# A change to a kernel

A Trainium2 kernel in Tile. Each change is traced through the code before it is run; then its result is given, and at the end why.

## The inputs

The reference program's inputs, by name, type and shape:

~~~text
x: float32 [4, 1024, 256]
cond_1024: float32 [4, 256]
ctx_1024: float32 [4, 77, 256]
L0_xcond_w_ada: float32 [256, 2304]
L0_xcond_b_ada: float32 [2304]
L0_xcond_w_qkv: float32 [256, 768]
L0_xcond_b_qkv: float32 [768]
L0_xcond_w_so: float32 [256, 256]
L0_xcond_b_so: float32 [256]
L0_xcond_w_q: float32 [256, 256]
L0_xcond_b_q: float32 [256]
L0_xcond_w_kv: float32 [256, 512]
L0_xcond_b_kv: float32 [512]
L0_xcond_w_co: float32 [256, 256]
L0_xcond_b_co: float32 [256]
L0_xcond_w_m1: float32 [256, 2048]
L0_xcond_b_m1: float32 [2048]
L0_xcond_w_m2: float32 [1024, 256]
L0_xcond_b_m2: float32 [256]
L1_xcond_ln_gamma: float32 [256]
L1_xcond_ln_beta: float32 [256]
L1_xcond_Wq: float32 [256, 256]
L1_xcond_Wk: float32 [256, 256]
L1_xcond_Wv: float32 [256, 256]
L1_xcond_router_W: float32 [768, 3]
L1_xcond_router_b: float32 [3]
L1_xcond_e_w1: float32 [3, 768, 512]
L1_xcond_e_b1: float32 [3, 512]
L1_xcond_e_w2: float32 [3, 512, 256]
L1_xcond_e_b2: float32 [3, 256]
L1_xcond_gate_w1: float32 [768, 256]
L1_xcond_gate_b1: float32 [256]
L1_xcond_gate_w2: float32 [256, 256]
L1_xcond_gate_b2: float32 [256]
L1_xcond_out_w: float32 [256, 256]
L1_xcond_out_b: float32 [256]
~~~

## The kernel

This version passes the check below. Parts that the changes do not touch are left out, as marked.

~~~python
from contextlib import ExitStack
import concourse.bass as bass
import concourse.tile as tile
from concourse import mybir
from concourse.masks import make_identity
from concourse._compat import with_exitstack
F16 = mybir.dt.float16
F32 = mybir.dt.float32
AF = mybir.ActivationFunctionType
ALU = mybir.AluOpType
AX = mybir.AxisListType
P = 128
C = 256
B = 4
L = 1024
LC = 77
H = 16
D = 16
V1 = D + 1
HID = 1024
E = 3
RH = 512
NEV = E * RH + C + E
NJ = (E * RH + C) // P
SENT = -3.0e38
MS = 1.0 / 64.0
NG = 8
DBG = None
MARKS = None
AHEAD = {}
HTAG = ""
# ... lines 32 to 41 stand in the diff
    thread = ["a"]
    class Urgent:
        def __init__(self, engine, name):
            self.engine, self.name = engine, name
        def __getattr__(self, op):
            f = getattr(self.engine, op)
            def issue(*args, **kw):
                ahead = AHEAD.get((thread[0], self.name), 0)
# ... lines 50 to 56 left out
    sp = nc.sync
    PSUM = bass.MemoryType.PSUM
    x_in, cond, ctxt = a["x"], a["cond_1024"], a["ctx_1024"]
    w0 = {k[len("L0_xcond_"):]: v for k, v in a.items() if k.startswith("L0_xcond_")}
    w1 = {k[len("L1_xcond_"):]: v for k, v in a.items() if k.startswith("L1_xcond_")}
    cp = ctx.enter_context(tc.tile_pool(name="cp", bufs=1))
    wp = ctx.enter_context(tc.tile_pool(name="wp", bufs=2))
    dram = ctx.enter_context(tc.tile_pool(name="dram", bufs=2, space=bass.MemoryType.DRAM))
    pp = ctx.enter_context(tc.tile_pool(name="pp", bufs=2, space=PSUM))
    def const(shape, dt, name):
        return cp.tile(shape, dt, tag=name, name=name)
    def mark(label):
        if MARKS is not None:
            MARKS.append((label, len(nc.cur_bb.bb.instructions)))
    uid = [0]
    def work(shape, dt, tag, bufs=None):
        uid[0] += 1
        return wp.tile(shape, dt, tag=tag, name=f"{tag}_{uid[0]}", bufs=bufs)
# ... lines 75 to 88 stand in the diff
        return psum(tag, PSB[tag])
    def kview(w):
        return w.rearrange("(k p) n -> p k n", p=P)
    def mm3(dst, pairs, bias=None):
        seq = []
        for lh, ll, rh, rl in pairs:
            seq += [(lh, rh), (lh, rl), (ll, rh)]
        if bias is not None:
# ... lines 97 to 99 left out
    def mm32(dst, pairs):
        for i, (l, r) in enumerate(pairs):
            pe.matmul(dst, l, r, start=(i == 0), stop=(i == len(pairs) - 1))
    def raw(shape):
        n = 1
        for s in shape[1:]:
            n *= s
        assert n <= 512
        t = work([P, 512], F32, "th", bufs=WB["th"])
        v = t[: shape[0], :n]
        if len(shape) == 3:
            v = v.rearrange("p (a b) -> p a b", a=shape[1])
        elif len(shape) == 4:
            v = v.rearrange("p (a b c) -> p a b c", a=shape[1], b=shape[2])
        return v
    def split(hi, lo, src, scale=1.0):
        act.activation(hi, src, AF.Copy, scale=scale)
        dve.scalar_tensor_tensor(lo, src, scale, hi, op0=ALU.mult, op1=ALU.subtract)
    def load_split(hi, lo, src, scale=1.0):
# ... lines 119 to 121 left out
    id32 = const([P, P], F32, "id32")
    make_identity(nc, id32)
    id16 = const([P, P], F16, "id16")
    dve.tensor_copy(id16, id32)
    mhalf = const([P, 4], F32, "mhalf")
    pool.memset(mhalf, -0.5)
    ones2 = const([2, P], F16, "ones2")
    pool.memset(ones2, 1.0)
    vecs = [
# ... lines 131 to 173 stand in the diff
        for j in range(4):
            which, half = j // 2, j % 2
# ... lines 176 to 189 stand in the diff
            g = work([P, C], F32, f"g{s}", bufs=1)
            sp.dma_start(g, gd[s, b].partition_broadcast(P))
            gate_cache[(s, b)] = g
        return gate_cache[(s, b)]
    def mod_cols(s, b):
        return [(modT[:, s, 1, h, b:b + 1], modT[:, s, 0, h, b:b + 1]) for h in range(2)]
    W = {}
    def weight(name, src, kt, n, step, scale=1.0):
        hi, lo = const([P, kt, n], F16, name + "_h"), const([P, kt, n], F16, name + "_l")
        v = kview(src)
        for i in range(0, n, step):
            load_split(hi[:, :, i:i + step], lo[:, :, i:i + step], v[:, :, i:i + step], scale)
        W[name] = (hi, lo)
    brow = const([2, 6, C], F16, "brow")
    def bias_row(i, src_ap, scale=1.0):
        r = work([P, C], F32, "tg", bufs=1)[:1]
        act.activation(r, src_ap, AF.Copy, scale=scale)
        act.activation(brow[0:1, i, :], r, AF.Copy)
# ... lines 208 to 215 stand in the diff
    kst = const([P, 8, 512], F16, "kst")
    qcs = const([P, 8, 512], F16, "qcs")
    pool.memset(kst, 1.0 / MS)
    NVX = 4
    vxs = []
    for i in range(NVX):
        v = const([P, H * V1 + D], F32, f"vx{i}")
# ... lines 223 to 225 left out
    for i in range(2):
        pc = const([P, NCH * P], F32, f"pc{i}")
        pool.memset(pc[:, HC:], 0.0)
        pcs.append(pc)
    w3s = []
    for i in range(2):
        t3 = const([P, 2, 2 * P], F16, f"w3_{i}")
# ... lines 233 to 262 stand in the diff
        count[name] += 1
        return r
    EV1 = 3 * LC - P + 2
    xt = {}
# ... lines 267 to 276 left out
    def ln_a(th, tiles, eps):
# ... lines 278 to 285 left out
        rs2 = work([P, 2], F32, "rs2" + th, bufs=2)
        pool.tensor_tensor(rs2[:, :n], rs[:, :n], mhalf[:, :n], op=ALU.pow)
        nb = work([P, 2], F32, "nb" + th, bufs=2)
        dve.scalar_tensor_tensor(nb[:, :n], mv[:, :n, 0], -1.0, rs2[:, :n], op0=ALU.mult, op1=ALU.mult)
        r = []
        for i, x in enumerate(tiles):
            xn = work([P, C], F32, "xn" + th, bufs=WB["xn" + th])
# ... lines 293 to 300 stand in the diff
                pe.transpose(tv[:, h, i * P:(i + 1) * P], xn[:, h * P:(h + 1) * P], id32)
        for h in range(2):
            h32 = work([P, C], F32, "h32" + th, bufs=2)
            act.activation(h32, tv[:, h, :], AF.Identity, scale=ab[h][0], bias=ab[h][1])
            dve.tensor_copy(hT[:, 0, h, off:off + C], h32)
            pool.tensor_sub(hT[:, 1, h, off:off + C], h32, hT[:, 0, h, off:off + C])
    def hl(hT, sl):
        return [(hT[:, 0, kt, sl], hT[:, 1, kt, sl]) for kt in range(2)]
    def feat_mm(dst, w, c0, hT, sl):
        wh, wl = w
        mm3(dst, [(wh[:, kt, c0:c0 + P], wl[:, kt, c0:c0 + P], hh, hlo) for kt, (hh, hlo) in enumerate(hl(hT, sl))])
    def tok_mm(dst, hls, w, c0, n, bias=None):
# ... lines 313 to 322 stand in the diff
        return f
    def stack(dst, f, parts):
        uid[0] += 1
        fd = dram.tile([2, C, 512], F16, tag="fd", name=f"fd_{uid[0]}", bufs=4)
        for i in range(2):
            sp.dma_start(fd[i].rearrange("(j p) t -> p j t", p=P), f[i])
        for i, which in enumerate(parts):
# ... lines 330 to 337 stand in the diff
        act.activation(dst[:, 0], tv, AF.Copy)
        dve.tensor_sub(dst[:, 1], tv, dst[:, 0])
    def residual(th, x, t, g):
        y = work([P, C], F32, "res" + th, bufs=1)
        dve.tensor_mul(y, t, g)
        pool.tensor_add(x, x, y)
    def self_attention(gr):
        b = gr // 2
        t0 = 4 * (gr % 2)
        for w in range(4):
            x = work([P, C], F32, "x", bufs=14)
            r0 = 64 + P * (t0 + w)
            if r0 + P <= L:
                sp.dma_start(x, x_in[b, r0:r0 + P, :])
            else:
                sp.dma_start(x[:64], x_in[b, r0:L, :])
                sp.dma_start(x[64:], x_in[b, 0:64, :])
            xt[(gr, w)] = x
# ... lines 356 to 362 stand in the diff
            weight("qkv", w0["w_qkv"], 2, 768, 256)
        kf = fm_split(C, W["qkv"], "b_k", hT)
        stack(kst, kf, (0, 1, 0))
        qf = fm_split(0, W["qkv"], "b_qs", hT)
        stack(qst, qf, (0, 0, 1))
        vx = []
        for i in range(2):
            t = ps_a()
# ... lines 371 to 380 left out
        for w in range(4):
            for j in range(2):
                ts = [ps_s(), ps_s()]
                for i in range(8):
                    p0, s = 64 * (i % 2), 4 * j + i // 2
# ... lines 386 to 411 left out
        g0 = gate(0, b)
        yield
        oes, ons = {}, {}
        for step in range(6):
            if step < 4:
                w = step
                po = ps_a()
                for j in range(2):
                    ts = [ps_s(), ps_s()]
                    for i in range(8):
                        p0, s = 64 * (i % 2), 4 * j + i // 2
# ... lines 423 to 425 left out
                    for k in range(2):
                        pt = work([P, 512], F32, "pt", bufs=WB["pt"])
                        act.activation(pt, ts[k], AF.Exp, scale=0.25)
                        for i in range(4):
                            hd = 8 * j + 2 * i + k
# ... lines 431 to 435 left out
            if 0 <= step - 1 < 4:
                w = step - 1
                oe = oes.pop(w)
                t = ps_t()
                for j in range(4):
                    pe.transpose(t[:, j * P:(j + 1) * P], oe[:, j * P:(j + 1) * P], id32)
                tv = t.rearrange("p (j k i e) -> p j i k e", j=2, k=2, e=32)
                rc = work([P, 2, 4, 2], F32, "rc", bufs=2)
                ons[w] = work([P, C], F32, "on", bufs=WB["on"])
                ov = ons[w].rearrange("p (j i k d) -> p j i k d", j=2, k=2, d=D)
                for j in range(2):
                    dve.reciprocal(rc[:, j], tv[:, j, :, :, D])
                    dve.tensor_tensor(ov[:, j], tv[:, j, :, :, :D],
                                      rc[:, j].unsqueeze(3).broadcast_to([P, 4, 2, D]), op=ALU.mult)
            if 0 <= step - 2 < 4:
                w = step - 2
                oT = work([P, 2, 2, P], F16, "oT", bufs=2)
                to_features(ons.pop(w), oT)
                t = ps_a()
                tok_mm(t[:, :C], hl(oT, slice(0, P)), W["so"], 0, C, bias=0)
                residual("a", X[w], t[:, :C], g0)
                dbg("x1", gr, w, X[w])
            yield
    def cross_attention(gr):
        b = gr // 2
# ... lines 461 to 476 stand in the diff
            bias_row(1, row_of(w0["b_co"]))
        kcs, vcs, g1 = kcs_of(b), vcs_of(b), gate(1, b)
        yield
        pcq, ons = {}, {}
        for n in range(9):
            if n < 8:
# ... lines 483 to 489 stand in the diff
                              kcs[p0:p0 + 48, s, :], start=True, stop=True)
                sv = sc.rearrange("p (h k n) -> p h k n", k=2, n=LC)
                for k in range(2):
                    act.activation(sv[:, :, k, :], ts[k][:, :4 * LC].rearrange("p (h n) -> p h n", n=LC), AF.Copy)
                ta = work([P, 8, 8], F32, "ta", bufs=2)
                tb = work([P, 8, 8], F32, "tb", bufs=2)
                heads = [sc[:, i * LC:(i + 1) * LC] for i in range(8)]
# ... lines 497 to 507 left out
                act.activation(pc[:, :HC], pc[:, :HC], AF.Exp, scale=0.25)
                dve.scalar_tensor_tensor(pc[:, :HC], sc, SENT, pc[:, :HC], op0=ALU.is_equal, op1=ALU.mult)
                pcq[n] = pc
            if n >= 1:
                w, hf = (n - 1) // 2, (n - 1) % 2
                pc = pcq.pop(n - 1)
# ... lines 514 to 537 stand in the diff
                dve.tensor_tensor(on[:, hf * P:(hf + 1) * P].rearrange("p (h d) -> p h d", d=D), tv[:, :, :D],
# ... lines 539 to 650 stand in the diff
            for i in range(0, RH, C):
                r.append((w1["e_w1"][e][:, i:i + C], w1["e_b1"][e][i:i + C], e * RH + i, C))
        r.append((w1["gate_w1"], w1["gate_b1"], E * RH, C))
        r.append((w1["router_W"], w1["router_b"], E * RH + C, E))
        return r
    def l1_weights():
        hi, lo = const([P, 2, NJ * P], F16, "w1_h"), const([P, 2, NJ * P], F16, "w1_l")
        for src, _, c0, n in ev_chunks()[:-1]:
# ... lines 659 to 683 stand in the diff
                mm32(t[:LC, :n], [(vT[kt][:, b * LC:(b + 1) * LC], r[:, kt, :]) for kt in range(2)])
# ... lines 685 to 690 stand in the diff
        ob = work([P, C], F32, "y", bufs=WB["y"])[:1]
        sp.dma_start(ob, w1["out_b"].unsqueeze(0))
        hi, lo = const([P, E, 4, C], F16, "w2_h"), const([P, E, 4, C], F16, "w2_l")
        for e in range(E):
            r = [raw([P, 2, C]) for _ in range(2)]
            for k in range(2):
                sp.dma_start(r[k], kview(w1["e_w2"][e])[:, 2 * k:2 * k + 2, :])
            e2 = [work([P, 512], F32, "c32", bufs=WB["c32"]) for _ in range(2)]
            for h in range(2):
                t = ps_t()
                for k in range(4):
                    pe.transpose(t[:, k * P:(k + 1) * P], r[k // 2][:, k % 2, h * P:(h + 1) * P], id32)
                act.activation(e2[h], t, AF.Copy)
            for k in range(4):
                t = ps_m()
                mm32(t[:, :C], [(e2[h][:, k * P:(k + 1) * P], ow[:, h, :]) for h in range(2)])
                act.activation(hi[:, e, k, :], t[:, :C], AF.Copy, scale=0.25)
                dve.scalar_tensor_tensor(lo[:, e, k, :], t[:, :C], 0.25, hi[:, e, k, :],
# ... lines 709 to 715 stand in the diff
    def down(acc, u, wts, first, last, bias):
        seq = []
        for i in range(2):
            tl = slice(i * P, (i + 1) * P)
            d = acc[:, i * C:(i + 1) * C]
            for k in range(2):
                rh, rl = wts[k]
                seq += [(d, u[:, 0, k, tl], rh), (d, u[:, 0, k, tl], rl), (d, u[:, 1, k, tl], rh)]
        if last:
            seq += [(acc[:, i * C:(i + 1) * C], ones2, bias) for i in range(2)]
        for q, (d, l, r) in enumerate(seq):
            pe.matmul(d, l, r, start=(first and q == 0), stop=(last and q == len(seq) - 1), skip_group_check=True)
    def halves(s32):
        u = work([P, 2, 2, C], F16, "u", bufs=WB["u"])
        sv = s32.rearrange("p (k n) -> p k n", k=2)
        act.activation(u[:, 0], sv, AF.Copy)
        pool.tensor_sub(u[:, 1], sv, u[:, 0])
        return u
# ... lines 734 to 740 stand in the diff
    def ff_front(h):
        xns = ln_a("t", pair(h), 1e-6)
        yield
        hM[h] = work([P, 2, 2, C], F16, "hB", bufs=1)
        ln_b("t", xns, mod_cols(2, h // 4), hM[h], 0)
        yield
    def ff_body(h):
        hT = hM.pop(h)
        acc = ps_acc()
        wh, wl = W["m2"]
        g2 = gate(2, h // 4)
        for jp in range(4):
            c32 = work([P, 512], F32, "c32", bufs=WB["c32"])
            th = work([P, 512], F32, "th", bufs=WB["th"])
# ... lines 755 to 762 left out
                dve.scalar_tensor_tensor(c32[:, sl], t[:, C:], col("b_m1", 8 + j), c32[:, sl],
                                         op0=ALU.add, op1=ALU.mult)
# ... lines 765 to 768 left out
            if jp < 3:
                yield
        for i, x in enumerate(pair(h)):
            residual("t", x, acc[:, i * C:(i + 1) * C], g2)
            dbg("x3", h // 2, 2 * (h % 2) + i, x)
        yield
    brg = const([2, C], F16, "brg")
    def second_setup():
# ... lines 777 to 783 stand in the diff
        sp.dma_start(brg[1:2, :], lo)
    def second_front(h):
        b = h // 4
        ab, ev = a_of(b), ev_of(b)
        xns = ln_a("t", pair(h), 1e-5)
        yield
        hT = work([P, 2, 2, C], F16, "hC", bufs=2)
        ln_b("t", xns, [(col("gamma", i), col("beta", i)) for i in range(2)], hT, 0)
        yield
        t = ps_t("t")
        for i in range(2):
            mm3(t[:, i * LC:(i + 1) * LC],
                [(hh, hlo, ab[:, 0, kt, :], ab[:, 1, kt, :])
                 for kt, (hh, hlo) in enumerate(hl(hT, slice(i * P, (i + 1) * P)))])
        tv = t[:, :2 * LC].rearrange("p (i k) -> p i k", i=2)
        mx = work([P, 2], F32, "mx", bufs=2)
        dve.tensor_reduce(mx, tv, AX.X, ALU.max, negate=True)
# ... lines 801 to 810 left out
        for i in range(2):
            dve.tensor_scalar_mul(w3[:, i, 0:LC], ew[:, i, :], ri[:, i:i + 1])
            dve.scalar_tensor_tensor(w3[:, i, 2 * LC:3 * LC], ew[:, i, :], ri[:, i:i + 1], w3[:, i, 0:LC],
                                     op0=ALU.mult, op1=ALU.subtract)
        dve.tensor_copy(w3[:, :, LC:2 * LC], w3[:, :, 0:LC])
        yield
        t = ps_t("t", F16, 1024)
        tv = t[:, :512].rearrange("p (k n) -> p k n", k=2)
        for i in range(2):
            for k in range(2):
                pe.transpose(tv[:, k, i * P:(i + 1) * P], w3[:, i, k * P:(k + 1) * P], id16)
        wT = work([P, 2, C], F16, "wT", bufs=2)
        act.activation(wT, tv, AF.Copy)
        yield
        rh, rl = sA["r"]
        t = ps_t("t")
        for i in range(2):
            tl = slice(i * P, (i + 1) * P)
            seq = []
            for kt, (hh, hlo) in enumerate(hl(hT, tl)):
                seq += [(hh, rh[:, kt, :]), (hh, rl[:, kt, :]), (hlo, rh[:, kt, :])]
            seq.append((wT[:, 0, tl], ev[:, 0, NJ * P:]))
# ... lines 833 to 835 left out
        tv = t[:, :2 * E].rearrange("p (i e) -> p i e", i=2)
        rm = work([P, 2], F32, "rm", bufs=2)
        dve.tensor_reduce(rm, tv, AX.X, ALU.max, negate=True)
# ... lines 839 to 848 left out
    def second_body(h):
        hT, wT, ev, pr = hL.pop(h)
        X = pair(h)
# ... lines 852 to 854 left out
        for e in range(E + 1):
            acc = ps_acc("al")
            nj = 2 if e < E else 1
            for jp in range(nj):
                t = ps_m("pl")
                for k in range(2):
                    c0 = e * RH + (2 * jp + k) * P
                    cs = slice(c0, c0 + P)
# ... lines 863 to 869 left out
                th = work([P, 512], F32, "th", bufs=WB["th"])
# ... lines 871 to 878 left out
                down(acc, u, wts, jp == 0, jp == nj - 1, brow[:, 3 + e, :] if e < E else brg)
                if jp == 0 and e < E:
                    yield
            for i in range(2):
                d = acc[:, i * C:(i + 1) * C]
                if e == 0:
                    act.activation(ys[i], d, AF.Copy, scale=pr[:, i, 0:1])
                elif e < E:
                    dve.scalar_tensor_tensor(ys[i], d, pr[:, i, e:e + 1], ys[i], op0=ALU.mult, op1=ALU.add)
                else:
                    tg = work([P, C], F32, "tg", bufs=1)
                    act.activation(tg, d, AF.Tanh, scale=0.5)
                    dve.scalar_tensor_tensor(ys[i], tg, 1.0, ys[i], op0=ALU.add, op1=ALU.mult)
                    pool.tensor_add(ys[i], ys[i], X[i])
                    if DBG is None:
                        store(h // 2, 2 * (h % 2) + i, ys[i])
            yield
    live, nstep = {}, {}
    NEEDS = {
        ("S", 1): lambda i: [("S", i - 1, 8)],
        ("X", 0): lambda i: [("S", i, 8)],
# ... lines 900 to 906 left out
    def step(kind, i):
        n = NG if kind in "SX" else 2 * NG
        if 0 <= i < n:
            k = nstep.get((kind, i), -1) + 1
            for other, j, least in NEEDS.get((kind, k), lambda i: [])(i):
                assert j < 0 or nstep.get((other, j), -1) >= least, (kind, i, k, other, j, least)
        if not 0 <= i < n:
            return []
        if (kind, i) not in live:
            live[(kind, i)] = STAGE[kind](i)
        nstep[(kind, i)] = nstep.get((kind, i), -1) + 1
        return [(f"{kind}{i}.{nstep[(kind, i)]}", live[(kind, i)])]
    STAGE = {"S": self_attention, "X": cross_attention, "M": ff_body, "L": second_body, "f": ff_front,
# ... lines 920 to 935 stand in the diff
            for c in PLAN_T:
                if c == "f" and h < 0:
# ... lines 938 to 943 stand in the diff
            for i, (label, g) in enumerate(plan):
                steps.append(((i + 0.5) / len(plan), k, label, g))
        steps.sort(key=lambda v: v[:2])
        for _, k, label, g in steps:
            mark(label)
            thread[0] = "at"[k]
            next(g)
# ... lines 951 to 959 left out
def build(nc, inputs):
    import numpy as _np
    arrays, args = {}, {}
    for name in _INS:
        v = _np.ascontiguousarray(inputs[name])
        arrays[f"in_{name}_dram"] = v
        args[name] = nc.dram_tensor(f"in_{name}_dram", v.shape, mybir.dt.from_np(v.dtype), kind="ExternalInput").ap()
# ... lines 967 to 977 left out
~~~

## The check

Each version is built for the chip and then run in the instruction-level simulator with its race detector on. The run must end, and the outputs must be finite and agree with the reference within bounds. A version can fail by a data race, a semaphore race, a deadlock, NaN or inf, wrong values, a read of memory that it has not written, or a refusal by the build. The simulator fills memory that was never written with NaN and refuses most reads of bytes that still belong to an earlier tile. Tile gives a tile its slot at its first write; tiles of one tag take their slots in the order in which the code first writes them, while other ready work may be reordered; a deadlock over slots is found when the kernel is built.

## Change 1, to the kernel above

~~~diff
--- before.py
+++ after.py
@@ -32,10 +32,18 @@
 PLAN_A = "S X S X S X S X S X S X S X S X S X Xn Xn S S Xn Xn".split()
 PLAN_T = "M r M r M r M L L f s L f L s L L L".split()
 WB = {"hA": 1, "fm": 3, "xna": 2, "xnt": 2, "u": 2, "y": 2, "th": 4, "c32": 2, "pt": 2, "oe": 2, "on": 2}
-TAG = {"pl": "pm", "pf": "pm", "al": "acc"}
+TAG = {"px": "pa", "pl": "pm", "pf": "pm", "al": "acc"}
 PSB = {"pa": 4, "pm": 2, "acc": 2}
 NCH = 5
 HC = 8 * LC
+def heads_of(c):
+    return P * c // LC, min((P * c + P - 1) // LC, 7)
+VOFF, NV = [], 0
+for _ in range(2):
+    VOFF.append([])
+    for _c in range(NCH):
+        VOFF[-1].append(NV)
+        NV += (heads_of(_c)[1] - heads_of(_c)[0] + 1) * V1
 @with_exitstack
 def pixart_kernel(ctx: ExitStack, tc: tile.TileContext, a: dict, out: bass.AP):
     nc = tc.nc
@@ -75,14 +83,18 @@
     def psum(tag, bufs, shape=(P, 512), dt=F32):
         uid[0] += 1
         return pp.tile(list(shape), dt, tag=tag, name=f"{tag}_{uid[0]}", bufs=bufs)
-    def ps_a():
-        return psum("pa", PSB["pa"])
+    def ps_a(tag="pa"):
+        tag = TAG.get(tag, tag)
+        return psum(tag, PSB[tag])
+    def ps_x():
+        return ps_a("px")
     ps_s = ps_a
     def ps_m(tag="pm"):
         tag = TAG.get(tag, tag)
         return psum(tag, PSB[tag])
     def ps_t(th="a", dt=F32, n=512):
-        tag = "pa" if th == "a" else TAG.get("pf", "pf")
+        tag = {"a": "pa", "x": "px", "t": "pf"}[th]
+        tag = TAG.get(tag, tag)
         return psum(tag, PSB[tag], (P, n), dt)
     def ps_acc(tag="acc"):
         tag = TAG.get(tag, tag)
@@ -131,43 +143,41 @@
         ("b_ada", w0["b_ada"], 18), ("b_k", w0["b_qkv"][C:2 * C], 2), ("b_qs", w0["b_qkv"][0:C], 2),
         ("b_v", w0["b_qkv"][2 * C:3 * C], 2), ("b_q", w0["b_q"], 2), ("b_kc", w0["b_kv"][0:C], 2),
         ("b_m1", w0["b_m1"], 16), ("gamma", w1["ln_gamma"], 2), ("beta", w1["ln_beta"], 2),
+        ("e_b2", w1["e_b2"].rearrange("e c -> (e c)"), 6),
     ]
-    nvec = sum(v[2] for v in vecs) + 6
-    vrow = raw([nvec, P])
-    at, cols = 0, {}
-    for name, ap, n in vecs:
-        sp.dma_start(vrow[at:at + n, :], ap.rearrange("(n p) -> n p", p=P))
-        cols[name] = at
-        at += n
-    cols["e_b2"] = at
-    sp.dma_start(vrow[at:at + 6, :], w1["e_b2"].rearrange("e (n p) -> (e n) p", p=P))
+    cols, nvec = {}, 0
+    for name, _, n in vecs:
+        cols[name] = nvec
+        nvec += n
     vcol = const([P, nvec], F32, "vcol")
-    t = ps_t()
-    pe.transpose(t[:, :nvec], vrow, id32[:nvec, :nvec])
-    act.activation(vcol, t[:, :nvec], AF.Copy)
     hbm1 = const([P, 8], F32, "hbm1")
-    dve.tensor_scalar_mul(hbm1, vcol[:, cols["b_m1"]:cols["b_m1"] + 8], 0.5)
-    def col(name, i=0):
-        return vcol[:, cols[name] + i:cols[name] + i + 1]
-    condr = raw([B, C])
-    sp.dma_start(condr, cond)
     condT = const([P, 2, B], F32, "condT")
     siluT = const([P, 2, B], F32, "siluT")
-    t = ps_t()
-    for kt in range(2):
-        pe.transpose(t[:, kt * B:(kt + 1) * B], condr[:, kt * P:(kt + 1) * P], id32[:B, :B])
-    tv = t[:, :2 * B].rearrange("p (k b) -> p k b", k=2)
-    act.activation(condT, tv, AF.Copy)
-    act.activation(siluT, tv, AF.Tanh, scale=0.5)
-    dve.scalar_tensor_tensor(siluT, siluT, 1.0, condT, op0=ALU.add, op1=ALU.mult)
-    dve.tensor_scalar_mul(siluT, siluT, 0.5)
     modT = const([P, 3, 2, 2, B], F32, "modT")
     gd = dram.tile([3, B, C], F32, tag="gd", name="gd", bufs=1)
-    for s in range(3):
+    def first_setup():
+        condr = raw([B, C])
+        sp.dma_start(condr, cond)
+        vrow = raw([nvec, P])
+        for name, ap, n in vecs:
+            sp.dma_start(vrow[cols[name]:cols[name] + n, :], ap.rearrange("(n p) -> n p", p=P))
+        t = ps_t()
+        for kt in range(2):
+            pe.transpose(t[:, kt * B:(kt + 1) * B], condr[:, kt * P:(kt + 1) * P], id32[:B, :B])
+        tv = t[:, :2 * B].rearrange("p (k b) -> p k b", k=2)
+        act.activation(condT, tv, AF.Copy)
+        act.activation(siluT, tv, AF.Tanh, scale=0.5)
+        dve.scalar_tensor_tensor(siluT, siluT, 1.0, condT, op0=ALU.add, op1=ALU.mult)
+        dve.tensor_scalar_mul(siluT, siluT, 0.5)
+        t = ps_t()
+        pe.transpose(t[:, :nvec], vrow, id32[:nvec, :nvec])
+        act.activation(vcol, t[:, :nvec], AF.Copy)
+        dve.tensor_scalar_mul(hbm1, vcol[:, cols["b_m1"]:cols["b_m1"] + 8], 0.5)
+    def modulation(s, ps):
         wa = [raw([P, 2, C]) for _ in range(2)]
-        t = ps_a()
         for i in range(2):
             sp.dma_start(wa[i], kview(w0["w_ada"])[:, :, 768 * s + C * i:768 * s + C * (i + 1)])
+        t = ps()
         for j in range(4):
             mm32(t[:, j * B:(j + 1) * B],
                  [(wa[j // 2][:, kt, (j % 2) * P:(j % 2 + 1) * P], siluT[:, kt, :]) for kt in range(2)])
@@ -176,14 +186,17 @@
             dve.tensor_scalar(
                 modT[:, s, which, half, :], t[:, j * B:(j + 1) * B],
                 col("b_ada", 6 * s + j), float(which), op0=ALU.add, op1=ALU.add)
+    def modulation_gate(s, ps):
         wg = raw([P, 2, C])
         sp.dma_start(wg, kview(w0["w_ada"])[:, :, 768 * s + 512:768 * s + 768])
-        t = ps_a()
+        bg = work([P, C], F32, "xnt", bufs=WB["xnt"])
+        sp.dma_start(bg[:B], w0["b_ada"][768 * s + 512:768 * s + 768].partition_broadcast(B))
+        t = ps()
         mm32(t[:B, :C], [(siluT[:, kt, :], wg[:, kt, :]) for kt in range(2)])
-        bg = work([P, C], F32, "resa", bufs=1)
-        sp.dma_start(bg[:B], w0["b_ada"][768 * s + 512:768 * s + 768].partition_broadcast(B))
         dve.tensor_add(bg[:B], t[:B, :C], bg[:B])
         sp.dma_start(gd[s], bg[:B])
+    def col(name, i=0):
+        return vcol[:, cols[name] + i:cols[name] + i + 1]
     gate_cache = {}
     def gate(s, b):
         if (s, b) not in gate_cache:
@@ -208,8 +221,8 @@
         lo = work([1, C], F16, "brl", bufs=1)
         dve.tensor_sub(lo, r, brow[0:1, i, :])
         sp.dma_start(brow[1:2, i, :], lo)
-    def row_of(ap):
-        r = work([P, C], F32, "resa", bufs=1)[:1]
+    def row_of(ap, tag="resa"):
+        r = work([P, C], F32, tag, bufs=WB.get(tag, 1))[:1]
         sp.dma_start(r, ap.unsqueeze(0))
         return r
     qst = const([P, 8, 512], F16, "qst")
@@ -233,30 +246,33 @@
         pool.memset(t3, 0.0)
         pool.memset(t3[:, :, 3 * LC:3 * LC + 2], 1.0)
         w3s.append(t3)
-    kd = dram.tile([P, 8, B, LC], F16, tag="kd", name="kd", bufs=1)
-    vd = dram.tile([B, P, 2, NCH, 2, 3 * V1], F16, tag="vd", name="vd", bufs=1)
-    ad = dram.tile([B, P, 2, 2, LC], F16, tag="ad", name="ad", bufs=1)
+    N = B * LC
+    kf = dram.tile([2, C, N], F16, tag="kf", name="kf", bufs=1)
+    vd = dram.tile([B, P, NV], F32, tag="vd", name="vd", bufs=1)
+    ad = dram.tile([P, 2, 2, N], F16, tag="ad", name="ad", bufs=1)
     evd = dram.tile([B, 2 * P, NEV], F16, tag="evd", name="evd", bufs=1)
     per = {}
-    def per_batch(name, b, shape, bufs, loads):
+    def per_batch(name, b, shape, bufs, loads, dt=F16):
         if (name, b) not in per:
-            t = work(shape, F16, name, bufs=bufs)
+            t = work(shape, dt, name, bufs=bufs)
             for dst, src in loads(t):
                 sp.dma_start(dst, src)
             per[(name, b)] = t
         return per[(name, b)]
     def kcs_of(b):
         return per_batch("kcs", b, [P, 8, LC], 2, lambda t: [
-            (t[64 * i:64 * i + 48], kd[64 * i:64 * i + 48, :, b, :]) for i in range(2)])
+            (t[64 * a2 + D * i:64 * a2 + D * (i + 1)],
+             kf[which].rearrange("(s a d) n -> a d s n", a=2, d=D)[a2][:, :, b * LC:(b + 1) * LC])
+            for i, which in enumerate((0, 1, 0)) for a2 in range(2)])
     def vcs_of(b):
-        return per_batch("vcs", b, [P, 2, NCH, 2, 3 * V1], 2, lambda t: [(t, vd[b])])
+        return per_batch("vcs", b, [P, NV], 2, lambda t: [(t, vd[b])], F32)
     def a_of(b):
-        return per_batch("ab", b, [P, 2, 2, LC], 2, lambda t: [(t, ad[b])])
+        return per_batch("ab", b, [P, 2, 2, LC], 2, lambda t: [
+            (t.rearrange("p k j n -> p (k j) n"),
+             ad.rearrange("p k j n -> p (k j) n")[:, :, b * LC:(b + 1) * LC])])
     def ev_of(b):
         return per_batch("ev", b, [P, 2, NEV], 1, lambda t: [
             (t[:, 0, :], evd[b, :P, :]), (t[:EV1, 1, :], evd[b, P:P + EV1, :])])
-    def heads_of(c):
-        return P * c // LC, min((P * c + P - 1) // LC, 7)
     count = {"vx": 0, "pc": 0, "w3": 0}
     def rotate(name, lst):
         r = lst[count[name] % len(lst)]
@@ -293,8 +309,8 @@
             pool.tensor_scalar(xn, x, rs2[:, i:i + 1], nb[:, i:i + 1], op0=ALU.mult, op1=ALU.add)
             r.append(xn)
         return r
-    def ln_b(th, xns, ab, hT, off):
-        t = ps_t(th)
+    def ln_b(th, xns, ab, hT, off, ps=None):
+        t = ps_t(ps or th)
         tv = t.rearrange("p (h n) -> p h n", h=2)
         for i, xn in enumerate(xns):
             for h in range(2):
@@ -313,10 +329,10 @@
         wh, wl = w
         b = None if bias is None else (ones2, brow[:, bias, :])
         mm3(dst, [(hh, hlo, wh[:, kt, c0:c0 + n], wl[:, kt, c0:c0 + n]) for kt, (hh, hlo) in enumerate(hls)], b)
-    def fm_split(c0, w, bias, hT):
+    def fm_split(c0, w, bias, hT, ps=None):
         f = [work([P, 2, 512], F16, "fm", bufs=WB["fm"]) for _ in range(2)]
         for j in range(2):
-            t = ps_a()
+            t = (ps or ps_a)()
             feat_mm(t, w, c0 + j * P, hT, slice(0, 512))
             act.activation(f[0][:, j, :], t, AF.Identity, bias=col(bias, j))
             dve.scalar_tensor_tensor(f[1][:, j, :], t, col(bias, j), f[0][:, j, :], op0=ALU.add, op1=ALU.subtract)
@@ -330,8 +346,8 @@
             for a2 in range(2):
                 p0 = 64 * a2 + D * i
                 sp.dma_start(dst[p0:p0 + D], fd[which].rearrange("(s a d) t -> a d s t", a=2, d=D)[a2])
-    def to_features(o, dst):
-        t = ps_t()
+    def to_features(o, dst, th="a"):
+        t = ps_t(th)
         for h in range(2):
             pe.transpose(t[:, h * P:(h + 1) * P], o[:, h * P:(h + 1) * P], id32)
         tv = t[:, :C].rearrange("p (h n) -> p h n", h=2)
@@ -356,7 +372,7 @@
         X = [xt[(gr, w)] for w in range(4)]
         xns = [ln_a("a", X[2 * i:2 * i + 2], 1e-6) for i in range(2)]
         yield
-        hT = work([P, 2, 2, 512], F16, "hA" + HTAG, bufs=WB["hA"])
+        hT = work([P, 2, 2, 512], F16, "hA", bufs=WB["hA"])
         for i in range(2):
             ln_b("a", xns[i], mod_cols(0, b), hT, i * C)
         if gr == 0:
@@ -461,16 +477,14 @@
         X = [xt[(gr, w)] for w in range(4)]
         if gr == 0:
             weight("q", w0["w_q"], 2, C, C)
-            cross_setup()
-            ev_setup()
-        hT = work([P, 2, 2, 512], F16, "hA", bufs=WB["hA"])
+        hT = work([P, 2, 2, 512], F16, "hA" + HTAG, bufs=WB["hA"])
         for i in range(2):
             xn = ln_a("a", X[2 * i:2 * i + 2], 1e-6)
             yield
-            ln_b("a", xn, mod_cols(1, b), hT, i * C)
+            ln_b("a", xn, mod_cols(1, b), hT, i * C, "x")
             if i == 0:
                 yield
-        qf = fm_split(0, W["q"], "b_q", hT)
+        qf = fm_split(0, W["q"], "b_q", hT, ps_x)
         stack(qcs, qf, (0, 0, 1))
         if gr == 0:
             weight("co", w0["w_co"], 2, C, C)
@@ -483,7 +497,7 @@
                 w, hf = n // 2, n % 2
                 sc = work([P, HC], F32, "sc", bufs=2)
                 pc = rotate("pc", pcs)
-                ts = [ps_s(), ps_s()]
+                ts = [ps_x(), ps_x()]
                 for i in range(8):
                     p0, s = 64 * (i % 2), 4 * hf + i // 2
                     pe.matmul(ts[i % 2][:, (i // 2) * LC:(i // 2 + 1) * LC], qcs[p0:p0 + 48, s, w * P:(w + 1) * P],
@@ -514,24 +528,19 @@
                 if hf == 0:
                     ons[w] = work([P, C], F32, "onx", bufs=1)
                 on = ons[w]
-                ph = work([P, 2, NCH, P], F16, "ph", bufs=1)
+                ph = work([P, NCH, P], F32, "ph", bufs=1)
                 for c0, nn in ((0, 4), (4, 1)):
-                    t = ps_t()
+                    t = ps_t("x")
                     for c in range(nn):
                         pe.transpose(t[:, c * P:(c + 1) * P], pc[:, (c0 + c) * P:(c0 + c + 1) * P], id32)
-                    tv = t[:, :nn * P].rearrange("p (c n) -> p c n", c=nn)
-                    act.activation(ph[:, 0, c0:c0 + nn, :], tv, AF.Copy)
-                    dve.tensor_sub(ph[:, 1, c0:c0 + nn, :], tv, ph[:, 0, c0:c0 + nn, :])
-                po = ps_a()
+                    act.activation(ph[:, c0:c0 + nn, :], t[:, :nn * P].rearrange("p (c n) -> p c n", c=nn), AF.Copy)
+                po = ps_x()
                 NO = 8 * V1
                 for c in range(NCH):
                     h0, h1 = heads_of(c)
-                    m = (h1 - h0 + 1) * V1
-                    dst = po[:, h0 * V1:h0 * V1 + m]
-                    rh, rl = vcs[:, hf, c, 0, :m], vcs[:, hf, c, 1, :m]
-                    for i, (l, r) in enumerate([(ph[:, 0, c, :], rh), (ph[:, 0, c, :], rl), (ph[:, 1, c, :], rh)]):
-                        pe.matmul(dst, l, r, start=(c == 0 and i == 0), stop=(c == NCH - 1 and i == 2),
-                                  skip_group_check=True)
+                    pe.matmul(po[:, h0 * V1:(h1 + 1) * V1], ph[:, c, :],
+                              vcs[:, VOFF[hf][c]:VOFF[hf][c] + (h1 - h0 + 1) * V1],
+                              start=(c == 0), stop=(c == NCH - 1), skip_group_check=True)
                 tv = po[:, :NO].rearrange("p (h e) -> p h e", e=V1)
                 rc = work([P, 8], F32, "rcc", bufs=2)
                 dve.reciprocal(rc, tv[:, :, D])
@@ -539,112 +548,102 @@
                                   rc.unsqueeze(2).broadcast_to([P, 8, D]), op=ALU.mult)
                 if hf == 1:
                     oT = work([P, 2, 2, P], F16, "oT", bufs=2)
-                    to_features(on, oT)
-                    t = ps_a()
+                    to_features(on, oT, "x")
+                    t = ps_x()
                     tok_mm(t[:, :C], hl(oT, slice(0, P)), W["co"], 0, C, bias=1)
                     residual("a", X[w], t[:, :C], g1)
                     dbg("x2", gr, w, X[w])
             yield
-    def cross_setup():
-        ctxT = work([P, 2 * NEV], F16, "ev", bufs=1).bitcast(F32)[:, :2 * B * LC].rearrange(
-            "p (k b n) -> p k b n", k=2, b=B)
+    sA = {}
+    def half_tile():
+        return work([P, 2, 2, C], F16, "u", bufs=WB["u"]).rearrange("p a b c -> p a (b c)")
+    def context_setup():
+        ctxT = work([P, 2 * NEV], F16, "ev", bufs=1).bitcast(F32)[:, :2 * N].rearrange("p (k n) -> p k n", k=2)
         for b in range(B):
             r = raw([LC, C])
             sp.dma_start(r, ctxt[b])
-            t = ps_t()
+            t = ps_t("t")
             for kt in range(2):
                 pe.transpose(t[:, kt * LC:(kt + 1) * LC], r[:, kt * P:(kt + 1) * P], id32[:LC, :LC])
-            act.activation(ctxT[:, :, b, :], t[:, :2 * LC].rearrange("p (k n) -> p k n", k=2), AF.Copy)
+            act.activation(ctxT[:, :, b * LC:(b + 1) * LC], t[:, :2 * LC].rearrange("p (k n) -> p k n", k=2), AF.Copy)
         wk = raw([P, 2, C])
         sp.dma_start(wk, kview(w0["w_kv"])[:, :, 0:C])
-        f = [work([P, 2, 512], F16, "fm", bufs=WB["fm"]) for _ in range(2)]
-        N = B * LC
+        f = [half_tile() for _ in range(2)]
         for j in range(2):
-            t = ps_a()
-            mm32(t[:, :N], [(wk[:, kt, j * P:(j + 1) * P], ctxT[:, kt].rearrange("p b n -> p (b n)"))
-                            for kt in range(2)])
+            t = ps_m()
+            mm32(t[:, :N], [(wk[:, kt, j * P:(j + 1) * P], ctxT[:, kt, :]) for kt in range(2)])
             act.activation(f[0][:, j, :N], t[:, :N], AF.Identity, bias=col("b_kc", j))
             dve.scalar_tensor_tensor(f[1][:, j, :N], t[:, :N], col("b_kc", j), f[0][:, j, :N],
                                      op0=ALU.add, op1=ALU.subtract)
-        for i, which in enumerate((0, 1, 0)):
-            for al in range(8):
-                p0 = 64 * (al % 2) + D * i
-                sp.dma_start(kd[p0:p0 + D, al // 2::4].rearrange("p s b n -> p s (b n)"),
-                             f[which][al * D:(al + 1) * D, :, :N])
-        vz = work([P, HC], F32, "sc", bufs=2).bitcast(F16)[:, :2 * NCH * 6 * V1]
-        pool.memset(vz, 0.0)
-        for b in range(B):
-            sp.dma_start(vd[b].rearrange("p a c k n -> p (a c k n)"), vz)
+        for i in range(2):
+            sp.dma_start(kf[i].rearrange("(j p) n -> p j n", p=P), f[i][:, :, :N])
+        yield
         wv = raw([P, 2, C])
         sp.dma_start(wv, kview(w0["w_kv"])[:, :, C:2 * C])
         bv = raw([LC, C])
         sp.dma_start(bv, w0["b_kv"][C:2 * C].partition_broadcast(LC))
-        vh = [work([P, HC], F32, "sc", bufs=2).bitcast(F16)[:LC, :B * H * V1].rearrange("p (b n) -> p b n", b=B)
-              for _ in range(2)]
-        for k in range(2):
-            pool.memset(vh[k], 1.0 - k)
+        shifted = raw([LC, 2 * P + LC - 2])
+        pool.memset(shifted, 0.0)
+        dve.tensor_copy(shifted[:, P - 1:P - 1 + LC], id32[:LC, :LC])
         for b in range(B):
-            t = ps_a()
-            mm32(t[:LC, :C], [(ctxT[:, kt, b, :], wv[:, kt, :]) for kt in range(2)])
-            v32 = work([P, C], F32, "resa", bufs=1)
-            dve.tensor_add(v32[:LC], t[:LC, :C], bv)
-            vv = v32[:LC].rearrange("p (h d) -> p h d", d=D)
-            dst = [vh[k][:, b, :].rearrange("p (h e) -> p h e", e=V1)[:, :, :D] for k in range(2)]
-            act.activation(dst[0], vv, AF.Copy)
-            dve.tensor_sub(dst[1], vv, dst[0])
-        for hf in range(2):
-            for h in range(8):
+            t = ps_m()
+            mm32(t[:LC, :C], [(ctxT[:, kt, b * LC:(b + 1) * LC], wv[:, kt, :]) for kt in range(2)])
+            v = work([P, 512], F32, "c32", bufs=WB["c32"])[:LC, :H * V1]
+            vv = v.rearrange("p (h e) -> p h e", e=V1)
+            pool.memset(vv[:, :, D:], 1.0)
+            dve.tensor_tensor(vv[:, :, :D], t[:LC, :C].rearrange("p (h d) -> p h d", d=D),
+                              bv.rearrange("p (h d) -> p h d", d=D), op=ALU.add)
+            po = ps_acc()
+            for hf in range(2):
                 for c in range(NCH):
-                    lo, hi = max(h * LC, c * P), min((h + 1) * LC, (c + 1) * P)
-                    if lo < hi:
-                        h0 = heads_of(c)[0]
+                    h0, h1 = heads_of(c)
+                    for h in range(h0, h1 + 1):
+                        o = VOFF[hf][c] + (h - h0) * V1
+                        z = P - 1 - (h * LC - c * P)
                         hd = 8 * hf + h
-                        cs = slice((h - h0) * V1, (h - h0 + 1) * V1)
-                        for k in range(2):
-                            sp.dma_start(vd[:, lo - c * P:hi - c * P, hf, c, k, cs].rearrange("b p n -> p b n"),
-                                         vh[k][lo - h * LC:hi - h * LC, :, hd * V1:(hd + 1) * V1])
-        l1_scores_setup(ctxT)
-    sA = {}
-    def l1_scores_setup(ctxT):
-        N = B * LC
-        ctx2 = [ctxT[:, kt].rearrange("p b n -> p (b n)") for kt in range(2)]
+                        pe.matmul(po[:, o:o + V1], shifted[:, z:z + P], v[:, hd * V1:(hd + 1) * V1],
+                                  start=True, stop=True)
+            vs = work([P, 512], F32, "c32", bufs=WB["c32"])
+            act.activation(vs[:, :NV], po[:, :NV], AF.Copy)
+            sp.dma_start(vd[b], vs[:, :NV])
+            if b == 0 or b == B - 1:
+                yield
         wk = raw([P, 2, C])
         sp.dma_start(wk, kview(w1["Wk"]))
+        wq = raw([P, 2, C])
+        sp.dma_start(wq, kview(w1["Wq"]))
         kTs = [work([P, 512], F32, "c32", bufs=WB["c32"]) for _ in range(2)]
         for j in range(2):
             t = ps_m()
-            mm32(t[:, :N], [(wk[:, kt, j * P:(j + 1) * P], ctx2[kt]) for kt in range(2)])
+            mm32(t[:, :N], [(wk[:, kt, j * P:(j + 1) * P], ctxT[:, kt, :]) for kt in range(2)])
             act.activation(kTs[j][:, :N], t[:, :N], AF.Copy)
-        wq = raw([P, 2, C])
-        sp.dma_start(wq, kview(w1["Wq"]))
         wqT = raw([P, 2, C])
-        t = ps_t()
+        t = ps_t("t")
         for kt in range(2):
             for j in range(2):
                 pe.transpose(t[:, j * C + kt * P:j * C + (kt + 1) * P], wq[:, kt, j * P:(j + 1) * P], id32)
         act.activation(wqT, t.rearrange("p (j n) -> p j n", j=2), AF.Copy)
-        aa = [work([P, 2, 512], F16, "fm", bufs=WB["fm"]) for _ in range(2)]
+        aa = [half_tile() for _ in range(2)]
         for j in range(2):
             t = ps_m()
             mm32(t[:, :N], [(wqT[:, kt, j * P:(j + 1) * P], kTs[kt][:, :N]) for kt in range(2)])
             act.activation(aa[0][:, j, :N], t[:, :N], AF.Copy)
             dve.tensor_sub(aa[1][:, j, :N], t[:, :N], aa[0][:, j, :N])
         for k in range(2):
-            for b in range(B):
-                sp.dma_start(ad[b, :, k], aa[k][:, :, b * LC:(b + 1) * LC])
+            sp.dma_start(ad[:, k], aa[k][:, :, :N])
+        wv = raw([P, 2, C])
+        sp.dma_start(wv, kview(w1["Wv"]))
+        sA["vT"] = []
+        for j in range(2):
+            t = ps_m()
+            mm32(t[:, :N], [(wv[:, kt, j * P:(j + 1) * P], ctxT[:, kt, :]) for kt in range(2)])
+            vt = work([P, 2, 2, C], F16, "hC", bufs=2).rearrange("p a b c -> p (a b c)").bitcast(F32)[:, :N]
+            act.activation(vt, t[:, :N], AF.Copy)
+            sA["vT"].append(vt)
         rh, rl = const([P, 2, E], F16, "r_h"), const([P, 2, E], F16, "r_l")
         load_split(rh, rl, kview(w1["router_W"][0:C]))
         sA["r"] = (rh, rl)
-        wv = raw([P, 2, C])
-        sp.dma_start(wv, kview(w1["Wv"]))
-        vtd = dram.tile([P, 2, N], F32, tag="vtd", name="vtd", bufs=1)
-        for j in range(2):
-            t = ps_m()
-            mm32(t[:, :N], [(wv[:, kt, j * P:(j + 1) * P], ctx2[kt]) for kt in range(2)])
-            vt = work([P, 512], F32, "c32", bufs=WB["c32"])[:, :N]
-            act.activation(vt, t[:, :N], AF.Copy)
-            sp.dma_start(vtd[:, j, :], vt)
-        sA["vT"] = vtd
+        yield
     def ev_chunks():
         r = []
         for e in range(E):
@@ -659,25 +658,22 @@
             load_split(hi[:, :, c0:c0 + n], lo[:, :, c0:c0 + n], kview(src[0:C]))
         W["w1"] = (hi, lo)
     def ev_setup():
-        vT = []
-        for j in range(2):
-            vT.append(work([P, 512], F32, "c32", bufs=WB["c32"]))
-            sp.dma_start(vT[j][:, :B * LC], sA["vT"][:, j, :])
+        vT = sA["vT"]
         for src, bias, c0, n in ev_chunks():
             cs = slice(c0, c0 + n)
             r = raw([P, 2, n])
             sp.dma_start(r, kview(src[2 * C:3 * C]))
-            bb = work([P, C], F32, "resa", bufs=1)[:B]
+            bb = work([P, C], F32, "xnt", bufs=WB["xnt"])[:B]
             sp.dma_start(bb[:, :n], bias.partition_broadcast(B))
             t = ps_m()
             mm32(t[:B, :n], [(condT[:, kt, :], r[:, kt, :]) for kt in range(2)])
             dve.tensor_add(bb[:, :n], t[:B, :n], bb[:, :n])
-            ab = work([P, 2, 512], F16, "fm", bufs=WB["fm"])[:B]
+            ab = work([P, 2, C], F16, "wT", bufs=2)[:B]
             split(ab[:, 0, :n], ab[:, 1, :n], bb[:, :n])
             sp.dma_start(evd[:, 3 * LC:3 * LC + 2, cs], ab[:, :, :n])
             r = raw([P, 2, n])
             sp.dma_start(r, kview(src[C:2 * C]))
-            eh, el = [work([P, 2, 512], F16, "fm", bufs=WB["fm"])[:LC].rearrange("p a (c n) -> p (a c) n", n=C)
+            eh, el = [half_tile()[:LC].rearrange("p a (c n) -> p (a c) n", n=C)
                       for _ in range(2)]
             for b in range(B):
                 t = ps_m()
@@ -685,6 +681,7 @@
                 split(eh[:, b, :n], el[:, b, :n], t[:LC, :n])
             for i, e in enumerate((eh, el, eh)):
                 sp.dma_start(evd[:, i * LC:(i + 1) * LC, cs].rearrange("b p n -> p b n"), e[:, :, :n])
+            yield
     def w2_setup():
         ow = raw([P, 2, C])
         sp.dma_start(ow, kview(w1["out_w"]))
@@ -709,7 +706,7 @@
                                          op0=ALU.mult, op1=ALU.subtract)
             t = ps_m()
             mm32(t[:1, :C], [(col("e_b2", 2 * e + h), ow[:, h, :]) for h in range(2)])
-            eb = work([P, C], F32, "xna", bufs=WB["xna"])[:1]
+            eb = work([P, C], F32, "xnt", bufs=WB["xnt"])[:1]
             dve.tensor_add(eb, t[:1, :C], ob)
             bias_row(3 + e, eb, scale=0.5)
         W["w2"] = (hi, lo)
@@ -734,7 +731,7 @@
     def ff_setup():
         weight("m1", w0["w_m1"], 2, 2 * HID, 256)
         weight("m2", w0["w_m2"], 8, C, 64, scale=0.5)
-        bias_row(2, row_of(w0["b_m2"]))
+        bias_row(2, row_of(w0["b_m2"], "xnt"))
     def pair(h):
         return [xt[(h // 2, 2 * (h % 2) + i)] for i in range(2)]
     hM, hL = {}, {}
@@ -777,7 +774,7 @@
         l1_weights()
         w2_setup()
         weight("g2", w1["gate_w2"], 2, C, C, scale=0.5)
-        rg = row_of(w1["gate_b2"])
+        rg = row_of(w1["gate_b2"], "xnt")
         act.activation(brg[0:1, :], rg, AF.Copy)
         lo = work([1, C], F16, "brl", bufs=1)
         dve.tensor_sub(lo, rg, brg[0:1, :])
@@ -920,16 +917,16 @@
              "s": second_front}
     def plan_a(it):
         r = []
-        for c in PLAN_A:
-            r += step(c[0], it - 1 if c == "X" else it)
+        for n, c in enumerate(PLAN_A):
+            if it or n:
+                r += step(c[0], it - 1 if c == "X" else it)
         return r
-    def call(f, *args):
-        f(*args)
-        yield
     def plan_t(it):
         r = []
+        if it == 0:
+            r += setup_plan(0)
         if it == 1:
-            r += [("ms", call(ff_setup)), ("ls", call(second_setup))]
+            r += setup_plan(1)
         for h in (2 * it - 4, 2 * it - 3):
             if h == 0:
                 r += step("f", h) + step("f", h)
@@ -938,6 +935,22 @@
                     continue
                 r += step("s" if c == "r" else c, h - {"M": 0, "L": 1, "f": -1, "s": 0, "r": 1}[c])
         return r
+    def call(f, *args):
+        f(*args)
+        yield
+    ctxs = context_setup()
+    evs = ev_setup()
+    def setup_plan(it):
+        g0, g1, g2, m1, m2 = (call(f, s, ps_m) for f, s in (
+            (modulation_gate, 0), (modulation_gate, 1), (modulation_gate, 2), (modulation, 1), (modulation, 2)))
+        ms, ls = call(ff_setup), call(second_setup)
+        if it == 0:
+            return [("m", m1), ("C", ctxs), ("C", ctxs), ("m", g0), ("C", ctxs), ("m", g1), ("C", ctxs)]
+        return [("m", m2), ("m", g2), ("ms", ms)] + [("e", evs) for _ in ev_chunks()] + [("ls", ls)]
+    step("S", 0)
+    next(live[("S", 0)])
+    first_setup()
+    modulation(0, ps_a)
     for it in range(NG + 3):
         steps = []
         for k, plan in enumerate((plan_a(it), plan_t(it))):
~~~

### Trace

1. Hunk by hunk, touch points only.
 - Head: `TAG` gains `"px": "pa"`; `heads_of`, `VOFF` and `NV` are computed at module level.
 - `ps_a(tag)`, `ps_x`, and `ps_t` with th "x": PSUM tags.
 - `vecs` gains `e_b2`; `first_setup`, `modulation(s, ps)` and `modulation_gate(s, ps)` become functions. They touch `vcol`, `condT`, `siluT`, `modT`, `gd` and tags `th`, `xnt`.
 - `row_of` takes a tag.
 - DRAM tiles: `kf`, `vd` in F32 with `NV` columns, `ad` reshaped; the `kcs_of`, `vcs_of` and `a_of` loads follow.
 - `ln_b`, `fm_split` and `to_features` take a PSUM choice; `HTAG` moves to cross attention.
 - Cross attention: `ph` becomes F32, with one matmul per chunk.
 - `cross_setup` and `l1_scores_setup` become the generator `context_setup`; `ev_setup` becomes a generator; `vT` stays in SBUF under tag `hC`.
 - Plans: step 0 of group 0 is issued early, and `setup_plan` interleaves the setup with thread a.

2. PSUM tags. `px` resolves to `pa` before `PSB[tag]` is read, so no new tag arises. Totals are pa 4 + pm 2 + acc 2 = 8 banks, which matches the eight 2 KiB banks per partition that the Trainium skill's PSUM page gives. Closed.

3. `VOFF` and `NV`. With LC = 77, `heads_of` gives (0,1), (1,3), (3,4), (4,6), (6,7) for c = 0..4, widths 2+3+2+3+2 = 12 heads. That is 12·17 = 204 per half, so `NV` = 408. `po[:, :NV]` and `vs[:, :NV]` fit in 512 columns. Closed.

4. The `shifted` windows. Its width is 2·128+77−2 = 331, and the ones sit at column 127+k in row k. The output row is m = k + 77h − 128c.
 - h=0, c=0: z = 127, end 255.
 - h=4, c=3: z = 127−(308−384) = 203, end 331, exactly the width.
 - h=1, c=0: z = 50, the smallest.
 Rows outside a head come out zero, and every column range of `po` is written with its own `start=True`. Since each piece is one matmul with nothing accumulating, clearing the bank's bits loses no data. Closed by `start=True, stop=True`.

5. The attention product. `ph[:, c, :]` is F32 and `vcs[...]` is F32 [P, 17·heads]. The first chunk starts; the later ones add where bits are set and overwrite where clear. c = 0 covers heads 0–1, c = 1 covers heads 1–3, and so on. The result is right.

6. `kcs_of`: destination partitions 64·a2+16·i and 16 rows; source view `[16, 8, 77]`. The rows are s·32 + a·16 + d over 256, giving s = 8. It matches the `stack` pattern. Closed.

7. Generator counts. `context_setup` yields after `kf`, at b = 0, at b = 3 and at the end: 4, and the plan lists `ctxs` four times. `ev_setup` yields once per chunk, and the plan repeats it per `ev_chunks()`. Closed.

8. Is `vT` under tag `hC` held too long? It is written in iteration 0 and last read in `ev_setup` in iteration 1. `second_front` first takes `hC` when h ≥ 0, which is iteration 2. Closed. `th` is tighter: `wv`, `bv` and `shifted` stay live across a yield, leaving one of four slots to cycle. `modulation_gate` needs only one, and `load_split`'s body is left out. This stays a small doubt.

9. Who writes `gd` before its first read? In the earlier code all three gates were made before any group started. Now `sp.dma_start(gd[s], bg[:B])` lies in `modulation_gate`, scheduled by `setup_plan`. The reader is `gate(0, b)`, issuing `sp.dma_start(g, gd[s, b].partition_broadcast(P))`, called in `self_attention` at `g0 = gate(0, b)`. The question is which is emitted first.

10. Position of the writer. In iteration 0 `plan_t` has seven entries: m1, C, C, g0, C, g1, C. The PLAN_T loop adds none, as h = −4 and −3 are out of range. Sort keys are (i+0.5)/7, so m1 is 0.071, the C entries 0.214 and 0.357, and g0 3.5/7 = 0.5.

11. Position of the reader. `PLAN_A` has 11 S entries and 13 X entries. In iteration 0 the X entries give nothing (group −1), and `if it or n` drops the first S, whose step is issued before the loop. So `plan_a(0)` has ten entries, S0.1 to S0.10, with keys 0.05, 0.15, 0.25, 0.35 and so on.

12. In which S step is `gate(0, b)`? Some lines are left out, but the yields can be counted from the plan. The generator is resumed 11 times and must reach its final loop trip, which adds the residual of w = 3, without running past its end. So there are 11 yields. One follows `ln_a`, one follows `g0 = gate(0, b)`, and six are in `for step in range(6)`, which leaves 3 in the hidden lines. `gate` is therefore in segment 4, and loop trip `step` in segment 5+step. A cross check: `("X", 0)` needs S at 8, which is trip 3, where the residual of w = 1 is added; `ln_a` on `X[0:2]` needs exactly that. The count agrees.

13. S0.4 has key 3.5/10 = 0.35, before g0 at 0.5. In program order the load of `gd[0, 0]` into `g` precedes the only write of `gd[0]`. Dependencies come from the order of the code, so the later write is at most a write after a read; nothing makes the load wait for it. `g` is cached in `gate_cache[(0, 0)]`, so `residual` for groups 0 and 1 multiplies by that stale load. No earlier line writes `gd`: the preamble runs `first_setup()` and `modulation(0, ps_a)`, and neither touches it.

14. Remaining orders. `modT` for s = 0 is written in the preamble, before `ln_b` in S0.1. `modulation(1)` runs in iteration 0 and X0 starts in iteration 1. `gd[1]`, `kf` and `vd` are written in iteration 0 and read in iteration 1. `modulation(2)` and g2 come in iteration 1, with readers from iteration 2. Only `gd[0]` is out of order.

15. Weighing. The read of `gd[0, 0]` at 0.35 ahead of its write at 0.5 holds on every schedule. It reads DRAM that nothing has written, so NaN fill would otherwise spread through `x1`; the build could also stumble on a tile read ahead of its first write, which is the lesser possibility. The `th` pressure is only possible. The forecast is a failure as a read of memory never written.

Verdict before the run: it reads memory that it has not written, or goes out of bounds (chance of passing: 8 in 100).

### Result

The version produced NaN or inf.

~~~text
NonfiniteError: gd_82 has 32768 nan elements, 100%
~~~

## Trying a fix

Steps 9 to 13 found this fault: `gate(0, 0)` reads `gd[0, 0]` at key 0.35, before `modulation_gate(0, ps_m)` at 0.5. `gd_82` is likely the `gd` tile; 32768 is 128 × 256, the broadcast read, hence 100% NaN. The writer must be emitted first.

~~~diff
--- before.py
+++ after.py
@@ -946,5 +946,5 @@
         ms, ls = call(ff_setup), call(second_setup)
         if it == 0:
-            return [("m", m1), ("C", ctxs), ("C", ctxs), ("m", g0), ("C", ctxs), ("m", g1), ("C", ctxs)]
+            return [("m", g0), ("m", m1), ("C", ctxs), ("C", ctxs), ("C", ctxs), ("m", g1), ("C", ctxs)]
         return [("m", m2), ("m", g2), ("ms", ms)] + [("e", evs) for _ in ev_chunks()] + [("ls", ls)]
     step("S", 0)
~~~

With seven entries still in the plan, `g0` gets key 0.071, ahead of the reader in S0.4 at 0.35, so the load of `gd[0, 0]` waits for the store. `m1` moves to 0.214, still before cross attention, and `g1` keeps its place. No slot is added, and `wv`, `bv` and `shifted` span fewer entries. The remaining risk is a value fault in the new context setup that the NaN hid; the traced counts make that the smaller weight. Chance of passing: 85 in 100.

The patched version passed the check.

The NaN is gone, so moving `g0` first cures the fault; the patched version was not run on a chip. It gives up no part of the change, though the first two `ctxs` steps come later. The text before the run puts the reader "at 0.35", which is wrong: with the four `Xn` entries its key is 3.5/14 = 0.25. That the reader is S0.4 rests on yields inferred from left-out lines.

## Why change 1 failed

Tile draws dependencies from the order in which the code issues accesses, so a DRAM load issued ahead of its writer cannot wait for it. Before the change the `for s in range(3)` block wrote every gate row before any group started.

A chip would be harmed (not run): the code loads the gate before computing it, and `gate_cache` keeps that tile, so `residual` in groups 0 and 1 uses whatever DRAM held.

The trace in hindsight. The forecast of a failure and its cause were right; the run reported it as NaN. What decided it is the order of the two accesses in step 13, which stands although the reader's key given there does not.

Step 4 is false in "z = 50, the smallest": h=3, c=1 gives 127 − (231 − 128) = 24. That window still lies inside the 331 columns, so the step's conclusion stands.

Step 11 is false in "the X entries give nothing (group −1)". `step(c[0], it - 1 if c == "X" else it)` gives group `it` to the four `Xn` entries, so `plan_a(0)` has 14 entries, and the reader's keys in steps 11, 13 and 15 should be over 14. The reader still comes ahead of the writer at 0.5.

Step 14 is false for the same reason in "X0 starts in iteration 1" and in the reads of `gd[1]`, `kf` and `vd` "in iteration 1". X0.0 has key 8.5/14 = 0.607 in iteration 0, and X0.3, which issues the first of those reads, has 13.5/14 = 0.964. Their writers come earlier, in the failing and in the patched version: g1 has 5.5/7 = 0.786, and the third C, which finishes `vd`, 4.5/7 = 0.643. So `gd[0]` alone is out of order, as step 14 says.

Step 12 rested on left-out lines: three yields were inferred from the plan's eleven S entries, and both the message and the pass of the patched version agree with the order it gave.

The build stumbling, left open in step 15, did not happen. The `th` doubt of step 8 is settled too: a deadlock over slots is found when the kernel is built, and both versions got past the build.

To carry over. When one-off setup is moved into steps that are interleaved with its consumers by sort key, compute the key of each writer and of its first reader: a DRAM tile read earlier in the code than its write gets no dependency that could save it.
